# Fetching the next batch's node features and first adjacency tiles during the last attention layer, with the wait for the output store deferred

A Trainium2 kernel in raw Bass, reviewed for correctness before it was run.

## The reference

~~~python
import numpy as np
import jax
import jax.numpy as jnp
def _softmax(x, axis=-1):
    return jax.nn.softmax(x, axis=axis)
def _gelu(x):
    return jax.nn.gelu(x, approximate=True)
def _silu(x):
    return jax.nn.silu(x)
def _sigmoid(x):
    return jax.nn.sigmoid(x)
def _layernorm(x, axis=-1, eps=1e-5):
    m = jnp.mean(x, axis=axis, keepdims=True)
    v = jnp.var(x, axis=axis, keepdims=True)
    return (x - m) / jnp.sqrt(v + eps)
def _scatter_add(tgt, idx, src, axis=0):
    return tgt.at[idx].add(src)
def _segment_sum(src, seg, n):
    return jax.ops.segment_sum(src, seg, n)
kernel_name = 'mk_adj_resnorm_d4_adj_64_50afb9'
def setup_inputs(seed: int = 0):
    np.random.seed(seed)
    _w = jnp.asarray
    def _rec_inputs():
        import jax
        import jax.numpy as jnp
        _gk = jax.random.key(seed)
        x = -0.000929 + 1 * jax.random.normal(jax.random.fold_in(_gk, 1), (8, 2048, 64), jnp.float32)
        _a = jax.random.bernoulli(jax.random.fold_in(_gk, 2), 0.0078125, (8, 2048, 2048))
        _a = jnp.logical_or(_a, jnp.eye(2048, dtype=bool))
        adj = _a.astype(jnp.int32)
        return x, adj
    x, adj = _rec_inputs()
    def _L0_gnn_setup():
        import jax, jax.numpy as jnp
        import numpy as np
        B, N, F_IN, F_OUT = (8, 2048, 64, 64)
        ALPHA = 0.2
        NEG_INF = -9000000000000000.0
        LN_EPS = 1e-05
        key = jax.random.key(seed)
        ks = jax.random.split(key, 6)
        h = jax.random.normal(ks[0], (B, N, F_IN), dtype=jnp.float32)
        adj = jax.random.randint(ks[1], (B, N, N), 0, 2).astype(jnp.int32)
        adj = jnp.maximum(adj, jnp.eye(N, dtype=jnp.int32)[None])
        W = jax.random.normal(ks[2], (F_IN, F_OUT), dtype=jnp.float32) * 0.1
        a = jax.random.normal(ks[3], (2 * F_OUT,), dtype=jnp.float32) * 0.1
        W_res = jax.random.normal(ks[4], (F_IN, F_OUT), dtype=jnp.float32) * 0.1
        gamma = jnp.ones((F_OUT,), dtype=jnp.float32)
        beta = jnp.zeros((F_OUT,), dtype=jnp.float32)
        return {'h': h, 'adj': adj, 'W': W, 'a': a, 'W_res': W_res, 'gamma': gamma, 'beta': beta}
    _L0_gnn_all = _L0_gnn_setup()
    _L0_gnn_in = {k: v for k, v in _L0_gnn_all.items() if k in ('W', 'a', 'W_res', 'gamma', 'beta', )}
    del _L0_gnn_all
    def _L1_gnn_setup():
        import jax, jax.numpy as jnp
        import numpy as np
        NEG_BIG = -9000000000000000.0
        key = jax.random.key(seed)
        ks = jax.random.split(key, 6)
        B, N, C, F = (4, 4096, 64, 64)
        x = jax.random.normal(ks[0], (B, N, C), dtype=jnp.float32)
        adj = jax.random.randint(ks[1], (B, N, N), 0, 2, dtype=jnp.int32)
        W1 = jax.random.normal(ks[2], (C, F), dtype=jnp.float32) * (1.0 / np.sqrt(C))
        b1 = jnp.zeros((F,), dtype=jnp.float32)
        a1 = jax.random.normal(ks[3], (F,), dtype=jnp.float32) * (1.0 / np.sqrt(F))
        ba1 = jnp.zeros((1,), dtype=jnp.float32)
        a2 = jax.random.normal(ks[4], (F,), dtype=jnp.float32) * (1.0 / np.sqrt(F))
        ba2 = jnp.zeros((1,), dtype=jnp.float32)
        return {'x': x, 'adj': adj, 'W1': W1, 'b1': b1, 'a1': a1, 'ba1': ba1, 'a2': a2, 'ba2': ba2}
    _L1_gnn_all = _L1_gnn_setup()
    _L1_gnn_in = {k: v for k, v in _L1_gnn_all.items() if k in ('W1', 'b1', 'a1', 'ba1', 'a2', 'ba2', )}
    del _L1_gnn_all
    def _L2_gnn_setup():
        import jax, jax.numpy as jnp
        import numpy as np
        import math
        B, N, D, O, H = (2, 3072, 64, 64, 4)
        key = jax.random.key(seed)
        ks = jax.random.split(key, 8)
        x = jax.random.normal(ks[0], (B, N, D), dtype=jnp.float32)
        edge_index = jax.random.randint(ks[1], (B, N, N), 0, 2, dtype=jnp.int32)
        s = 1.0 / math.sqrt(D)
        Wv = jax.random.uniform(ks[2], (H, D, O), jnp.float32, -s, s)
        bv = jax.random.uniform(ks[3], (H, O), jnp.float32, -s, s)
        Wq = jax.random.uniform(ks[4], (H, D, O), jnp.float32, -s, s)
        bq = jax.random.uniform(ks[5], (H, O), jnp.float32, -s, s)
        Wk = jax.random.uniform(ks[6], (H, D, O), jnp.float32, -s, s)
        bk = jax.random.uniform(ks[7], (H, O), jnp.float32, -s, s)
        return {'x': x, 'edge_index': edge_index, 'Wv': Wv, 'bv': bv, 'Wq': Wq, 'bq': bq, 'Wk': Wk, 'bk': bk}
    _L2_gnn_all = _L2_gnn_setup()
    _L2_gnn_in = {k: v for k, v in _L2_gnn_all.items() if k in ('Wv', 'bv', 'Wq', 'bq', 'Wk', 'bk', )}
    del _L2_gnn_all
    def _L3_gnn_setup():
        import jax, jax.numpy as jnp
        import numpy as np
        B, N, D = (4, 4096, 64)
        key = jax.random.key(seed)
        k1, k2, k3 = jax.random.split(key, 3)
        x = jax.random.normal(k1, (B, N, D), dtype=jnp.float32)
        adj = jax.random.randint(k2, (B, N, N), 0, 2, dtype=jnp.int32)
        beta = jax.random.uniform(k3, (1,), dtype=jnp.float32)
        bias = jnp.array([1e-07], dtype=jnp.float32)
        return {'x': x, 'adj': adj, 'beta': beta, 'bias': bias}
    _L3_gnn_all = _L3_gnn_setup()
    _L3_gnn_in = {k: v for k, v in _L3_gnn_all.items() if k in ('beta', 'bias', )}
    del _L3_gnn_all
    return {
        "x": x,
        "adj": adj,
        "L0_gnn_W": _L0_gnn_in["W"],
        "L0_gnn_a": _L0_gnn_in["a"],
        "L0_gnn_W_res": _L0_gnn_in["W_res"],
        "L0_gnn_gamma": _L0_gnn_in["gamma"],
        "L0_gnn_beta": _L0_gnn_in["beta"],
        "L1_gnn_W1": _L1_gnn_in["W1"],
        "L1_gnn_b1": _L1_gnn_in["b1"],
        "L1_gnn_a1": _L1_gnn_in["a1"],
        "L1_gnn_ba1": _L1_gnn_in["ba1"],
        "L1_gnn_a2": _L1_gnn_in["a2"],
        "L1_gnn_ba2": _L1_gnn_in["ba2"],
        "L2_gnn_Wv": _L2_gnn_in["Wv"],
        "L2_gnn_bv": _L2_gnn_in["bv"],
        "L2_gnn_Wq": _L2_gnn_in["Wq"],
        "L2_gnn_bq": _L2_gnn_in["bq"],
        "L2_gnn_Wk": _L2_gnn_in["Wk"],
        "L2_gnn_bk": _L2_gnn_in["bk"],
        "L3_gnn_beta": _L3_gnn_in["beta"],
        "L3_gnn_bias": _L3_gnn_in["bias"],
    }
def reference(x, adj, L0_gnn_W, L0_gnn_a, L0_gnn_W_res, L0_gnn_gamma, L0_gnn_beta, L1_gnn_W1, L1_gnn_b1, L1_gnn_a1, L1_gnn_ba1, L1_gnn_a2, L1_gnn_ba2, L2_gnn_Wv, L2_gnn_bv, L2_gnn_Wq, L2_gnn_bq, L2_gnn_Wk, L2_gnn_bk, L3_gnn_beta, L3_gnn_bias):
    import jax
    import jax.numpy as jnp
    def _L0_gnn_ref(h, adj, W, a, W_res, gamma, beta):
        import jax, jax.numpy as jnp
        import numpy as np
        B, N, F_IN, F_OUT = (8, 2048, 64, 64)
        ALPHA = 0.2
        NEG_INF = -9000000000000000.0
        LN_EPS = 1e-05
        Wh = h @ W
        src = Wh @ a[:F_OUT]
        dst = Wh @ a[F_OUT:]
        e = jax.nn.leaky_relu(src[:, :, None] + dst[:, None, :], ALPHA)
        e = jnp.where(adj > 0, e, NEG_INF)
        attention = jax.nn.softmax(e, axis=-1)
        h_prime = jnp.einsum('bij,bjf->bif', attention, Wh)
        h_prime = h_prime + h @ W_res
        h_prime = jax.nn.elu(h_prime)
        mean = jnp.mean(h_prime, axis=-1, keepdims=True)
        var = jnp.var(h_prime, axis=-1, keepdims=True)
        return (h_prime - mean) * jax.lax.rsqrt(var + LN_EPS) * gamma + beta
    def _L1_gnn_ref(x, adj, W1, b1, a1, ba1, a2, ba2):
        import jax, jax.numpy as jnp
        import numpy as np
        NEG_BIG = -9000000000000000.0
        seq_fts = jnp.einsum('bnc,cf->bnf', x, W1) + b1
        f1 = seq_fts @ a1 + ba1[0]
        f2 = seq_fts @ a2 + ba2[0]
        logits = f1[:, None, :] + f2[:, :, None]
        logits = jax.nn.leaky_relu(logits, negative_slope=0.01)
        attention = jnp.where(adj > 0, logits, jnp.float32(NEG_BIG))
        coefs = jax.nn.softmax(attention, axis=1)
        ret = jnp.einsum('bij,bjf->bif', coefs, seq_fts)
        return jax.nn.elu(ret)
    def _L2_gnn_ref(x, edge_index, Wv, bv, Wq, bq, Wk, bk):
        import jax, jax.numpy as jnp
        import numpy as np
        import math
        B, N, D, O, H = (2, 3072, 64, 64, 4)
        dk = jnp.asarray(math.sqrt(x.shape[-1]), x.dtype)
        v = jnp.einsum('bnd,hdo->bhno', x, Wv) + bv[None, :, None, :]
        q = jnp.einsum('bnd,hdo->bhno', x, Wq) + bq[None, :, None, :]
        k = jnp.einsum('bnd,hdo->bhno', x, Wk) + bk[None, :, None, :]
        scores = jnp.einsum('bhno,bhmo->bhnm', q, k) / dk
        scores = jax.nn.leaky_relu(scores, 0.2)
        mask = -10000000000.0 * (1.0 - edge_index.astype(scores.dtype))
        scores = scores + mask[:, None, :, :]
        prop = jax.nn.softmax(scores, axis=-1)
        feats = jnp.einsum('bhnm,bhmo->bhno', prop, v)
        out = jnp.mean(feats, axis=1)
        return jax.nn.leaky_relu(out, 0.2)
    def _L3_gnn_ref(x, adj, beta, bias):
        import jax, jax.numpy as jnp
        import numpy as np
        B, N, D = (4, 4096, 64)
        norm2 = jnp.linalg.norm(x, ord=2, axis=2, keepdims=True)
        dots = jnp.einsum('bnd,bmd->bnm', x, x)
        denom = jnp.einsum('bni,bmi->bnm', norm2, norm2) + bias
        cos = beta * (dots / denom)
        mask = (1.0 - adj.astype(x.dtype)) * -1000000000.0
        P = jax.nn.softmax(cos + mask, axis=1)
        return jnp.einsum('bnm,bmd->bnd', P, x)
    x = _layernorm(x + _L0_gnn_ref(x, adj, L0_gnn_W, L0_gnn_a, L0_gnn_W_res, L0_gnn_gamma, L0_gnn_beta), axis=-1)
    x = _layernorm(x + _L1_gnn_ref(x, adj, L1_gnn_W1, L1_gnn_b1, L1_gnn_a1, L1_gnn_ba1, L1_gnn_a2, L1_gnn_ba2), axis=-1)
    x = _layernorm(x + _L2_gnn_ref(x, adj, L2_gnn_Wv, L2_gnn_bv, L2_gnn_Wq, L2_gnn_bq, L2_gnn_Wk, L2_gnn_bk), axis=-1)
    x = _layernorm(x + _L3_gnn_ref(x, adj, L3_gnn_beta, L3_gnn_bias), axis=-1)
    return x
_drawn_inputs = setup_inputs
def setup_inputs(seed=0):
    import zlib
    import numpy as np
    out = dict(_drawn_inputs(seed))
    spreads = {'L0_gnn_gamma': (1.0, 0.2), 'L0_gnn_beta': (0.0, 0.1), 'L1_gnn_b1': (0.0, 0.1)}
    factors = {'L2_gnn_Wq': 4.607, 'L2_gnn_bq': 8.0, 'L2_gnn_Wk': 4.546, 'L2_gnn_bk': 64.0}
    for name, (base, spread) in spreads.items():
        noise = np.random.default_rng([zlib.crc32(name.encode()), seed]).standard_normal(out[name].shape)
        drawn = base * np.exp(spread * noise) if base else spread * noise
        out[name] = jnp.asarray(drawn.astype(out[name].dtype))
    for name, factor in factors.items():
        out[name] = (out[name] * factor).astype(out[name].dtype)
    return out
~~~

## The kernel before

This version passed the check below.

Parts that the change does not touch are left out, as marked.

~~~python
from contextlib import ExitStack
import concourse.bass as bass
from concourse import mybir
F32 = mybir.dt.float32
BF16 = mybir.dt.bfloat16
I32 = mybir.dt.int32
ALU = mybir.AluOpType
ACT = mybir.ActivationFunctionType
AX = mybir.AxisListType.X
P = 128
BANK = 512
NO_EDGE = 9.0e15
LOWEST = -3.0e38
GAT_SLOPE = 0.2
COL_SLOPE = 0.01
EPS = 1e-5
HEADS = 4
def build(nc, x, adj, w0, w0_t, a0, gamma, beta, w1, w1_t, b1, a1, ba1, a2, ba2,
          wv, bv, wq, bq, wk, bk, cos_beta, cos_bias, out):
    B, N, D = x.shape
    T = N // P
    GROUP = BANK // P
    G = T // GROUP
    HALF = N // 2
    C = HEADS * D
    assert D * 2 == P and T == GROUP * G and N == 4 * BANK
    ctx = ExitStack()
    with ctx:
        def sb(name, shape, dt=F32):
            return ctx.enter_context(nc.sbuf_tensor(name, shape, dt))
        def sem(name):
            return ctx.enter_context(nc.semaphore(name))
# ... lines 33 to 86 left out
        lines = probs
        twice = probs[:, 0, :].rearrange("p (t e) -> p t e", t=T)
        halves = probs[:, 0, :]
        norm_row = probs[:, 1, :]
        v_norm = folded_in[:, 0:GROUP * D].rearrange("p (s d) -> p s d", s=GROUP)
        recips = relus[:, :, :].rearrange("p a b -> p (a b)").rearrange("p (s n) -> p s n", s=2)
        tmp_a = relus[:, 0, :].rearrange("p (t d) -> p t d", t=T)
        tmp_b = relus[:, 1, :].rearrange("p (t d) -> p t d", t=T)
        diag = relus[:, 2:4, :].rearrange("p a b -> p (a b)")
        q_k = (q_hh, q_mm, q_hl, k_hm, k_lh)
        q_k_other = (relus[:, 2, :].bitcast(BF16), relus[:, 3, :].bitcast(BF16),
                     v_head[:, :, :].rearrange("p t d -> p (t d)").bitcast(BF16), more_qk[0], more_qk[1])
        line_cols = probs[:, 1, :].bitcast(BF16).rearrange("p (r t c) -> p r t c", r=2, t=T)
        ps = ctx.enter_context(nc.psum_tensor("ps", [P, 8 * BANK], F32))
        S0, T0, O0, F0, C0 = 0, N, N + 2 * BANK, N + 3 * BANK, N
        r_scores = sem("r_scores")
        r_relu = sem("r_relu")
        r_scaled = sem("r_scaled")
        r_shift = sem("r_shift")
        r_probs = sem("r_probs")
        r_turned = sem("r_turned")
        r_evac_dve = sem("r_evac_dve")
        r_evac_act = sem("r_evac_act")
        r_product = sem("r_product")
        r_prod_out = sem("r_prod_out")
        r_folded = sem("r_folded")
        r_inv = sem("r_inv")
        r_mixed = sem("r_mixed")
        r_lrn = sem("r_lrn")
        landed = sem("landed")
        zeroed = sem("zeroed")
        made = sem("made")
        loads = [
            (w0_sb[0:D, 0:2 * D], w0), (w1_sb[0:D, 0:D], w1), (wv_sb[0:D, :], wv),
            (wq_sb[0:D, :, 0:D], wq), (wq_sb[0:D, :, D:P], wq),
            (wk_sb[0:D, :, 0:D], wk), (wk_sb[0:D, :, D:P], wk),
            (w0t_sb[:, :], w0_t), (w1t_sb[:, :], w1_t),
            (a_cols[:, 0:2], a0), (a_cols[:, 2:3], a1), (a_cols[:, 3:4], a2), (b1_col[:, :], b1.rearrange("a d -> d a")),
            (ba_cols[:, 0:1], ba1.to_broadcast([P, 1])), (ba_cols[:, 1:2], ba2.to_broadcast([P, 1])),
            (b1_row[:, :], b1.to_broadcast([P, D])), (bv_row[:, :], bv.to_broadcast([P, C])),
            (gamma_row[:, :], gamma.to_broadcast([P, D])), (beta_row[:, :], beta.to_broadcast([P, D])),
            (bq_col[0:D, :], bq), (bq_col[D:P, :], bq), (bk_col[0:D, :], bk), (bk_col[D:P, :], bk),
            (cos_cols[:, 0:1], cos_beta.to_broadcast([P, 1])), (cos_cols[:, 1:2], cos_bias.to_broadcast([P, 1])),
        ]
        with nc.Block() as block:
            @block.sync
            def _(sp):
                sp.wait_ge(zeroed, 7)
                for dst, src in loads:
                    sp.dma_start(dst, src).then_inc(landed, 16)
            @block.gpsimd
            def _(pool):
                for t in (w0_sb, w1_sb, wv_sb, wq_sb, wk_sb, ident, line_bias):
                    pool.memset(t[:], 0.0).then_inc(zeroed, 1)
                pool.memset(ones[:], 1.0)
                pool.memset(plus_half[:], 0.5)
                pool.wait_ge(zeroed, 7)
                pool.affine_select(out=ident[:], in_=ident[:], compare_op=ALU.not_equal, fill=1.0, base=0,
                                   pattern=[[-1, P]], channel_multiplier=1).then_inc(made, 1)
            @block.vector
            def _(dve):
                dve.wait_ge(made, 1)
                dve.tensor_copy(ident_b[:], ident[:]).then_inc(made, 1)
                dve.wait_ge(landed, 16 * len(loads))
                dve.tensor_copy(b1_wide[:], b1_col[:].to_broadcast([D, P])).then_inc(made, 1)
                dve.tensor_scalar(bq_col[:], bq_col[:], float(D) ** -0.5, None, ALU.mult).then_inc(made, 1)
            @block.tensor
            def _(pe):
                pe.wait_ge(made, 4)
                pe.wait_ge(landed, 16 * len(loads))
                for c, wt in enumerate((w0t_sb, w1t_sb)):
                    pe.matmul(ps[0:D, 2 * c:2 * c + 2], wt[:], a_cols[:, 2 * c:2 * c + 2],
                              start=True, stop=True).then_inc(made, 1)
                for c in range(2):
                    pe.matmul(ps[:, BANK + c:BANK + c + 1], b1_wide[:], a_cols[:, 2 + c:3 + c],
                              start=True, stop=True).then_inc(made, 1)
            @block.scalar
            def _(act):
# ... lines 165 to 172 left out
        def wait_apart(eng, semaphore, value):
            if eng.engine not in bounds:
                bounds[eng.engine] = eng.alloc_register(f"bound_{len(bounds)}")
            bound = bounds[eng.engine]
            eng.reg_mov(bound, value)
            eng.wait_ge(made, 1)
            eng.wait_ge(semaphore, bound)
        x_landed = sem("x_landed")
        adj_landed = [sem(f"adj_landed{s}") for s in range(2)]
        adj_used = sem("adj_used")
        def adj_rows(sp, b, tile, slot):
            rows = adj.rearrange("b (t p) j -> b t p j", p=P)
            sp.dma_start(adj_in[:, slot, :], rows[b, tile]).then_inc(adj_landed[slot], 16)
        def load(b):
            with nc.Block() as block:
                @block.sync
                def _(sp):
                    sp.dma_start(nodes[:], x[b].rearrange("(t p) d -> p t d", p=P)).then_inc(x_landed, 16)
                    for slot in range(2):
                        adj_rows(sp, b, slot, slot)
                    wait_apart(sp, x_landed, b * 16 + 16)
        def load_adjacency(sp, b):
            with sp.Fori(1, T // 2) as pair:
                for slot in range(2):
                    sp.wait_ge(adj_used, b * T + pair * 2 + (slot - 1))
                    adj_rows(sp, b, pair * 2 + slot, slot)
        def make_mask(dve, b, g, k):
            dve.wait_ge(adj_landed[k % 2], b * (8 * T) + g * (8 * GROUP) + 16 * (k // 2 + 1))
            dve.tensor_scalar(mask[:, g * GROUP + k, :], adj_in[:, k % 2, :], 1.0, NO_EDGE,
                              ALU.subtract, ALU.mult).then_inc(adj_used, 1)
        doubled = sem("doubled")
        xt_ready = sem("xt_ready")
        xt_copied = sem("xt_copied")
        def transpose_nodes(turn):
            with nc.Block() as block:
                @block.gpsimd
                def _(pool):
                    pool.tensor_scalar(twice[:, :, D:P], nodes[:], 1.0, 0.0, ALU.mult, ALU.add).then_inc(doubled, 1)
                @block.vector
                def _(dve):
                    dve.tensor_copy(twice[:, :, 0:D], nodes[:]).then_inc(doubled, 1)
                    for q in (1, 3):
                        dve.wait_ge(xt_ready, turn * 4 + q + 1)
                        dve.tensor_copy(feat_t[:, q * BANK:(q + 1) * BANK], ps[:, q * BANK:(q + 1) * BANK])
                @block.tensor
                def _(pe):
                    pe.wait_ge(doubled, turn * 2 + 2)
                    for t in range(T):
                        mm = pe.transpose(ps[:, t * P:(t + 1) * P], twice[:, t, :], ident[:])
                        if t % 4 == 3:
                            mm.then_inc(xt_ready, 1)
                @block.scalar
                def _(act):
                    for q in (0, 2):
                        act.wait_ge(xt_ready, turn * 4 + q + 1)
                        act.activation(feat_t[:, q * BANK:(q + 1) * BANK], ps[:, q * BANK:(q + 1) * BANK], ACT.Copy)
        v_ready = sem("v_ready")
        line_step = sem("line_step")
        cols_zeroed = sem("cols_zeroed")
        cols_turned = sem("cols_turned")
        def node_operands(turn, layer):
            weights, stride, at = ((w0_sb, 2 * P, 2 * D), (w1_sb, P, D))[layer]
            with nc.Block() as block:
                @block.gpsimd
                def _(pool):
                    zero = line_cols[:, :, :, :].rearrange("p r t c -> p (r t c)").bitcast(F32)
                    pool.memset(zero, 0.0).then_inc(cols_zeroed, 1)
                    wait_apart(pool, cols_zeroed, turn * 3 + 1)
                    pool.memset(line_cols[:, 0, :, 3:6], 1.0).then_inc(cols_zeroed, 1)
                    pool.memset(line_cols[:, 1, :, 0:3], 1.0).then_inc(cols_zeroed, 1)
                @block.tensor
                def _(pe):
# ... lines 245 to 247 left out
                    mm.then_inc(v_ready, 1)
                    pe.wait_ge(cols_zeroed, turn * 3 + 3)
                    pe.wait_ge(line_step, turn * 8 + 8)
                    for r in range(2):
                        for t in range(T):
# ... lines 253 to 256 left out
                def _(dve):
                    products = ps[:, 0:T * stride].rearrange("p (t c) -> p t c", t=T)
                    dve.wait_ge(v_ready, turn + 1)
                    for r in range(2):
                        dve.tensor_scalar(line[:, r, :], products[:, :, at + r], line_bias[:, 2 * layer + r:2 * layer + r + 1],
                                          None, ALU.add).then_inc(line_step, 1)
                    if layer == 0:
                        dve.tensor_copy(mixed[:], products[:, :, D:2 * D]).then_inc(line_step, 1)
                        dve.tensor_copy(v_head[:], products[:, :, 0:D])
                    else:
                        dve.tensor_tensor(v_head[:], products[:, :, 0:D], b1_row[:].unsqueeze(1).to_broadcast([P, T, D]),
                                          ALU.add).then_inc(line_step, 1)
                    dve.wait_ge(line_step, turn * 8 + 3)
                    dve.wait_ge(cols_zeroed, turn * 3 + 3)
                    def parts(n):
                        dve.tensor_copy(line_cols[:, 0, :, n], line_hi[:, 0, :])
                        return dve.tensor_copy(line_cols[:, 1, :, 3 + n], line_hi[:, 1, :])
                    for n in range(2):
                        dve.tensor_copy(line_hi[:], line[:]).then_inc(line_step, 1)
                        dve.wait_ge(line_step, turn * 8 + (4 + 2 * n))
                        parts(n)
                        dve.tensor_tensor(line[:], line[:], line_hi[:], ALU.subtract).then_inc(line_step, 1)
                        dve.wait_ge(line_step, turn * 8 + (5 + 2 * n))
                    dve.tensor_copy(line_cols[:, 0, :, 2], line[:, 0, :])
                    dve.tensor_copy(line_cols[:, 1, :, 5], line[:, 1, :]).then_inc(line_step, 1)
                    wait_apart(dve, cols_turned, turn * 2 + 2)
                    dve.tensor_copy(k_hm[:], ps[:, HALF:N].bitcast(BF16))
                @block.scalar
                def _(act):
                    act.wait_ge(cols_turned, turn * 2 + 1)
                    act.activation(q_hh[:], ps[:, 0:HALF].bitcast(BF16), ACT.Copy)
        values_ready = sem("values_ready")
# ... lines 289 to 363 left out
        def copy_piece(act, pieces, head, t, first):
# ... lines 365 to 369 left out
            act.activation(piece[:, 1, :], ps[:, F0 + 3 * P:F0 + 4 * P], ACT.Identity,
                           bias=bk_col[:, head:head + 1]).then_inc(piece_copied, 1)
        def split_piece(pool, pieces, t, first):
            step = pieces * 4 + t * 4
            wait_apart(pool, piece_copied, pieces + t + 1)
            if not first:
                wait_apart(pool, piece_put, pieces + t)
            for n in range(2):
                pool.tensor_scalar(parts[:, n, :, :], piece[:], 1.0, 0.0, ALU.mult, ALU.add).then_inc(piece_split, 1)
                wait_apart(pool, piece_split, step + (2 * n + 1))
                pool.tensor_tensor(parts[:, 2, :, :] if n == 1 else piece[:], piece[:], parts[:, n, :, :],
                                   ALU.subtract).then_inc(piece_split, 1)
                if n == 0:
                    wait_apart(pool, piece_split, step + 2)
        def put_piece(dve, pieces, operands, t):
            hh, mm, hl, hm, lh = operands
# ... lines 386 to 396 left out
        def attention_rows(turn, passes, vals, weight, loading=None, following=None):
            n0 = turn * T
            p0 = turn * (T // 2)
            head, operands, pieces = following or (None, None, None)
            def groups(eng, body):
                body(0, True, False)
                with eng.Fori(1, G - 1) as g:
                    body(g, False, False)
                body(G - 1, False, True)
            with nc.Block() as block:
                if loading is not None:
                    @block.sync
                    def _(sp):
                        load_adjacency(sp, loading)
                if following:
                    @block.gpsimd
                    def _(pool):
                        split_piece(pool, pieces, 0, True)
                        with pool.Fori(1, T) as t:
                            split_piece(pool, pieces, t, False)
                @block.tensor
                def _(pe):
                    def scores(g, k, hf, free):
                        if not free:
                            pe.wait_ge(r_scaled, n0 * 2 + g * (2 * GROUP) + (2 * k + hf - 1))
                        tile = g * GROUP + k
                        if hf == 0 and loading is not None:
                            pe.wait_ge(adj_used, loading * T + g * GROUP + (k + 1))
                        for q in range(2):
                            col = hf * HALF + q * BANK
# ... lines 427 to 430 left out
                            mm = pe.matmul(dst, ident_b[:], mask[:, tile, col:col + BANK],
                                           start=False, stop=True)
                        mm.then_inc(r_scores, 1)
                    def transposes(g, k, chunks, first):
# ... lines 435 to 553 left out
                def _(dve):
                    def leaky(g, k, hf, free):
# ... lines 556 to 562 left out
                        if hf == 1:
                            dve.wait_ge(r_scaled, n0 * 2 + g * (2 * GROUP) + (2 * k + 2))
                            dve.tensor_reduce(shift[:, k % 2:k % 2 + 1], rowmax[:, k % 2, 0:2], AX, ALU.max,
                                              negate=True).then_inc(r_shift, 1)
                    def evacuate(g, k, c, first):
                        dve.wait_ge(r_turned, n0 * 4 + g * (4 * GROUP) + (4 * k + c + 1))
# ... lines 569 to 572 left out
                    def mix(g, s):
# ... lines 574 to 579 left out
                        prod = ps[:, F0:F0 + 2 * P].rearrange("p (k h d) -> p k d h", k=2, h=2)
                        dve.tensor_reduce(part[:, s], prod, AX, ALU.add).then_inc(r_mixed, 1)
                        dve.wait_ge(r_inv, pair + 1)
                        dve.wait_ge(r_mixed, p0 + g * 2 + (s + 1))
                        dve.tensor_tensor(part[:, s], part[:, s], zs.unsqueeze(2).to_broadcast([P, 2, D]),
                                          ALU.mult).then_inc(r_inv, 1)
                        dst = mixed[:, bass.ds(tile, 2), :]
                        dve.wait_ge(r_inv, pair + 2)
# ... lines 588 to 606 left out
                    for k in range(2):
                        for hf in range(2):
                            leaky(0, k, hf, True)
                        if k == 0 and loading is not None:
                            make_mask(dve, loading, 0, 2)
                    groups(dve, body)
                    if following:
# ... lines 614 to 618 left out
        c_relu = sem("c_relu")
        c_ln = sem("c_ln")
        c_recip = sem("c_recip")
        c_cos = sem("c_cos")
        c_scaled = sem("c_scaled")
        c_shift = sem("c_shift")
        c_probs = sem("c_probs")
        c_inv = sem("c_inv")
        c_values = sem("c_values")
        c_product = sem("c_product")
        c_prod_out = sem("c_prod_out")
        c_folded = sem("c_folded")
        def attention_columns(b, cosine):
            turn = b * 2 + (1 if cosine else 0)
            n0 = turn * T
            UNITS = 4 if cosine else 2
            u0 = b * (6 * T) + (2 * T if cosine else 0)
            def groups(eng, body):
                body(0, True, False)
                with eng.Fori(1, G - 1) as g:
                    body(g, False, False)
                body(G - 1, False, True)
            with nc.Block() as block:
                @block.tensor
                def _(pe):
                    def edges(dst, tile, i0, first_in_bank):
                        for u in range(4):
                            mm = pe.matmul(dst[:, u * P:(u + 1) * P], mask[:, i0 + u, bass.ds(tile * P, P)],
                                           ident_b[:], start=(first_in_bank and u == 0),
                                           stop=(u == 3), skip_group_check=True)
                        return mm
                    def scores(g, k, unit, first):
                        tile = g * GROUP + k
                        n = UNITS * k + unit
                        started = not (first and n < 2)
                        if started and cosine:
                            pe.wait_ge(c_cos, b * (4 * T) + g * (4 * GROUP) + (n - 1))
                        elif started:
                            pe.wait_ge(c_scaled, u0 + g * (UNITS * GROUP) + (n - 1))
                        if cosine:
                            dst = ps[:, S0 + (unit % 2) * BANK:S0 + (unit % 2 + 1) * BANK]
                            for i, (a, c) in enumerate(((q_hh, k_hm), (q_mm, k_hm), (q_hl, k_lh))):
# ... lines 661 to 701 left out
                    for c in range(2 * GROUP):
                        if c % GROUP == 0:
                            pe.wait_ge(c_prod_out, turn * 2 + c // GROUP + 1)
                        mm = pe.transpose(ps[:, c * P:(c + 1) * P], halves[:, c * P:(c + 1) * P], ident[:])
                    mm.then_inc(c_folded, 1)
# ... lines 707 to 744 left out
                def _(dve):
                    def normalize(g, k):
# ... lines 747 to 750 left out
                        dve.tensor_scalar(v_norm[:, k, :], v_head[:, tile, :], inv[:, bass.ds(tile, 1)], None,
                                          ALU.mult).then_inc(c_values, 1)
                    def times_recip(g, k, unit):
                        bank = S0 + (unit % 2) * BANK
                        dve.wait_ge(c_scores, u0 + g * (4 * GROUP) + (4 * k + unit + 1))
                        dve.scalar_tensor_tensor(probs_t[:, k, unit * BANK:(unit + 1) * BANK], ps[:, bank:bank + BANK],
                                                 cos_cols[:, 0:1], recips[:, k % 2, unit * BANK:(unit + 1) * BANK],
                                                 ALU.mult, ALU.mult).then_inc(c_cos, 1)
                    def add_mask(g, k, unit):
                        bank = S0 + HALF + (unit % 2) * BANK
# ... lines 761 to 770 left out
                    def body(g, first, last):
                        for k in range(GROUP):
                            if not first:
                                dve.wait_ge(c_product, n0 + g * GROUP + (k - 3))
                            if cosine:
# ... lines 776 to 782 left out
                                for unit in (2, 3):
                                    add_mask(g, k, unit)
                            else:
                                for unit in (0, 1):
                                    leaky(g, k, unit)
                            dve.wait_ge(c_scaled, u0 + g * (UNITS * GROUP) + UNITS * (k + 1))
                            dve.tensor_reduce(shift[:, k % 2:k % 2 + 1], rowmax[:, k % 2, 0:UNITS], AX, ALU.max,
                                              negate=True).then_inc(c_shift, 1)
                            if k > 0:
                                normalize(g, k - 1)
                            elif not first:
                                normalize(g - 1, GROUP - 1)
                    groups(dve, body)
                    normalize(G - 1, GROUP - 1)
                    dve.wait_ge(c_folded, turn + 1)
                    for bank in range(2):
                        dve.tensor_copy(mixed[:, 8 * bank:8 * bank + 8, :].rearrange("p (h u) d -> p h u d", h=2),
                                        ps[:, bank * BANK:(bank + 1) * BANK].rearrange("p (u h d) -> p h u d", u=4, h=2))
        done = [sem(f"done{h}") for h in range(2)]
        stored = sem("stored")
        PER_NORM = 12
        def half(v, h):
            tiles = slice(h * T // 2, (h + 1) * T // 2)
            return v[:, tiles] if len(v.shape) == 2 else v[:, tiles, :]
        def all_rows(v):
            return v.unsqueeze(2).to_broadcast([P, T // 2, D])
        def layer_norm(dve, act, at, src, scratch, dst):
            halves_of = [[half(v, h) for v in (src, scratch, dst, stat_a, stat_b, root)] for h in range(2)]
            if dve is not None:
                for h, (src, scratch, dst, mean, var, r) in enumerate(halves_of):
                    dve.wait_ge(done[h], at)
                    dve.tensor_reduce(mean, src, AX, ALU.add).then_inc(done[h], 1)
                for h, (src, scratch, dst, mean, var, r) in enumerate(halves_of):
                    dve.wait_ge(done[h], at + 1)
                    dve.tensor_scalar(mean, mean, 1.0 / D, None, ALU.mult).then_inc(done[h], 1)
                for h, (src, scratch, dst, mean, var, r) in enumerate(halves_of):
                    dve.wait_ge(done[h], at + 2)
                    dve.tensor_tensor(src, src, all_rows(mean), ALU.subtract).then_inc(done[h], 1)
            if act is not None:
                for h, (src, scratch, dst, mean, var, r) in enumerate(halves_of):
                    act.wait_ge(done[h], at + 3)
                    act.activation(scratch, src, ACT.Square).then_inc(done[h], 1)
            if dve is not None:
                for h, (src, scratch, dst, mean, var, r) in enumerate(halves_of):
                    dve.wait_ge(done[h], at + 4)
                    dve.tensor_reduce(var, scratch, AX, ALU.add).then_inc(done[h], 1)
                    dve.wait_ge(done[h], at + 5)
                    dve.tensor_scalar(var, var, 1.0 / D, EPS, ALU.mult, ALU.add).then_inc(done[h], 1)
            if act is not None:
                for h, (src, scratch, dst, mean, var, r) in enumerate(halves_of):
# ... lines 833 to 836 left out
            if dve is not None:
                for h, (src, scratch, dst, mean, var, r) in enumerate(halves_of):
                    dve.wait_ge(done[h], at + 8)
                    dve.scalar_tensor_tensor(r, mean, -0.5, mean, ALU.mult, ALU.mult).then_inc(done[h], 1)
                    dve.wait_ge(done[h], at + 9)
                    dve.tensor_tensor(r, r, var, ALU.mult).then_inc(done[h], 1)
                    dve.wait_ge(done[h], at + 10)
                    dve.scalar_tensor_tensor(r, r, 1.5, mean, ALU.add, ALU.mult).then_inc(done[h], 1)
                    dve.wait_ge(done[h], at + 11)
                    dve.tensor_tensor(dst, src, all_rows(r), ALU.mult).then_inc(done[h], 1)
            return at + PER_NORM
        def elu(dve, act, at, first_layer):
            halves_of = [[half(v, h) for v in (mixed, tmp_a, tmp_b)] for h in range(2)]
            if dve is not None:
                for h, (src, low, high) in enumerate(halves_of):
                    if not first_layer:
                        dve.wait_ge(done[h], at)
                    dve.tensor_scalar(low, src, 0.0, None, ALU.min).then_inc(done[h], 1)
            if act is not None:
                for h, (src, low, high) in enumerate(halves_of):
# ... lines 857 to 860 left out
            if dve is not None:
                for h, (src, low, high) in enumerate(halves_of):
                    dve.wait_ge(done[h], at + 2)
                    dve.scalar_tensor_tensor(low, low, -1.0, high, ALU.add, ALU.add).then_inc(done[h], 1)
            return at + 3
        STEPS = (3 + PER_NORM + 2 + 1 + PER_NORM, 3 + 1 + PER_NORM, 1 + 1 + PER_NORM, 1 + PER_NORM)
        PER_BATCH = sum(STEPS)
        def finish_layer(b, layer):
# ... lines 869 to 871 left out
            def steps(dve, act):
                at = base
                if layer == 0:
                    at = elu(dve, act, at, True)
                    at = layer_norm(dve, act, at, tmp_a, tmp_b, tmp_a)
                    if dve is not None:
                        for h in range(2):
                            A = half(tmp_a, h)
                            dve.wait_ge(done[h], at)
                            dve.tensor_tensor(A, A, G4, ALU.mult).then_inc(done[h], 1)
                        for h in range(2):
                            A = half(tmp_a, h)
                            dve.wait_ge(done[h], at + 1)
                            dve.tensor_tensor(A, A, B4, ALU.add).then_inc(done[h], 1)
                    at = at + 2
                elif layer == 1:
                    at = elu(dve, act, at, False)
                elif layer == 2:
                    if dve is not None:
                        for h in range(2):
                            H = half(mixed, h)
                            dve.scalar_tensor_tensor(half(tmp_a, h), H, GAT_SLOPE, H, ALU.mult, ALU.max).then_inc(done[h], 1)
                    at = at + 1
                if dve is not None:
                    for h in range(2):
                        if layer != 3:
                            dve.wait_ge(done[h], at)
                        dve.tensor_tensor(half(tmp_a, h), half(nodes, h), half(tmp_a if layer != 3 else mixed, h),
                                          ALU.add).then_inc(done[h], 1)
                return layer_norm(dve, act, at + 1, tmp_a, tmp_b, nodes)
            with nc.Block() as block:
                @block.vector
                def _(dve):
                    steps(dve, None)
                @block.scalar
                def _(act):
                    steps(None, act)
                if layer == 3:
                    @block.sync
                    def _(sp):
                        for h in range(2):
                            sp.wait_ge(done[h], base + STEPS[3])
                            sp.dma_start(out[b].rearrange("(t p) d -> p t d", p=P)[:, h * T // 2:(h + 1) * T // 2, :],
                                         half(nodes, h)).then_inc(stored, 16)
                        wait_apart(sp, stored, b * 32 + 32)
        n_step = sem("n_step")
        diag_made = sem("diag_made")
        row_made = sem("row_made")
        x_hi = sem("x_hi")
        x_rest = sem("x_rest")
        x_mid = sem("x_mid")
        def cosine_operands(b):
            lo, up = slice(0, D), slice(D, P)
            with nc.Block() as block:
                @block.scalar
                def _(act):
                    act.activation(tmp_a, nodes[:], ACT.Square).then_inc(n_step, 1)
                    act.activation(q_hh[:], feat_t[:], ACT.Copy).then_inc(x_hi, 1)
                    act.wait_ge(x_hi, b + 1)
# ... lines 931 to 939 left out
                def _(dve):
                    dve.wait_ge(n_step, b * 3 + 1)
                    dve.tensor_reduce(stat_a[:], tmp_a, AX, ALU.add).then_inc(n_step, 1)
                    dve.wait_ge(x_hi, b + 1)
                    dve.tensor_tensor(feat_t[:], feat_t[:], q_hh[:], ALU.subtract).then_inc(x_rest, 1)
# ... lines 945 to 947 left out
                    dve.tensor_tensor(diag.rearrange("p (t i) -> p t i", t=T), ident[:].unsqueeze(1).to_broadcast([P, T, P]),
                                      norms[:].unsqueeze(2).to_broadcast([P, T, P]), ALU.mult).then_inc(diag_made, 1)
                    dve.wait_ge(x_mid, b + 1)
                    dve.tensor_tensor(k_lh[lo, :], feat_t[lo, :], q_mm[lo, :], ALU.subtract)
                    dve.tensor_tensor(q_hl[up, :], feat_t[up, :], q_mm[up, :], ALU.subtract)
                @block.gpsimd
                def _(pool):
                    pool.tensor_scalar(v_head[:], nodes[:], 1.0, 0.0, ALU.mult, ALU.add)
                    pool.wait_ge(n_step, b * 3 + 2)
                    pool.tensor_tensor(norms[:], stat_a[:], plus_half[:], ALU.pow).then_inc(n_step, 1)
                @block.tensor
                def _(pe):
                    pe.wait_ge(diag_made, b + 1)
                    for q in range(4):
                        pe.matmul(ps[:, q * BANK:(q + 1) * BANK], ones[:], diag[:, q * BANK:(q + 1) * BANK],
                                  start=True, stop=True).then_inc(row_made, 1)
        with nc.Fori(0, B) as b:
            load(b)
            transpose_nodes(b * 4)
            node_operands(b * 2, 0)
            attention_rows(b * (1 + HEADS), [(q_hh, k_hm)], v_head, 1.0, loading=b)
            finish_layer(b, 0)
            transpose_nodes(b * 4 + 1)
            node_operands(b * 2 + 1, 1)
            attention_columns(b, False)
            finish_layer(b, 1)
            transpose_nodes(b * 4 + 2)
            head_values(b)
            first_head_operands(b)
            sets = (q_k, q_k_other)
            for h in range(HEADS):
                hh, mm, hl, hm, lh = sets[h % 2]
                following = None
                if h < HEADS - 1:
                    following = (h + 1, sets[(h + 1) % 2], (b * (HEADS - 1) + h) * T)
                attention_rows(b * (1 + HEADS) + (h + 1), [(hh, hm), (mm, hm), (hl, lh)],
                               values[:, :, h * D:(h + 1) * D], 1.0 / HEADS, following=following)
            finish_layer(b, 2)
            transpose_nodes(b * 4 + 3)
            cosine_operands(b)
            attention_columns(b, True)
            finish_layer(b, 3)
def kernel(x, adj, L0_gnn_W, L0_gnn_a, L0_gnn_W_res, L0_gnn_gamma, L0_gnn_beta, L1_gnn_W1, L1_gnn_b1, L1_gnn_a1,
           L1_gnn_ba1, L1_gnn_a2, L1_gnn_ba2, L2_gnn_Wv, L2_gnn_bv, L2_gnn_Wq, L2_gnn_bq, L2_gnn_Wk, L2_gnn_bk,
           L3_gnn_beta, L3_gnn_bias):
    import numpy as np
    import concourse.bacc as bacc
    from concourse.bass_utils import run_bass_kernel_spmd
    def flat(a):
        return np.ascontiguousarray(np.asarray(a))
    a0 = flat(L0_gnn_a)
    arrays = {
        "x": flat(x), "adj": flat(adj),
        "w0": np.concatenate([flat(L0_gnn_W), flat(L0_gnn_W_res)], axis=1),
        "w0_t": flat(flat(L0_gnn_W).T),
# ... lines 1003 to 1015 left out
    args = [nc.dram_tensor(f"in_{n}", a.shape, mybir.dt.from_np(a.dtype), kind="ExternalInput").ap()
            for n, a in arrays.items()]
    out = nc.dram_tensor("out", arrays["x"].shape, F32, kind="ExternalOutput").ap()
# ... lines 1019 to 1022 left out
~~~

## The change

The kernel used to begin each batch by loading the nodes and waiting for them, and to end it by waiting for the output store. This version loads the next batch's node features and its first two adjacency tiles while the cosine attention runs. The features land in a bfloat16 operand buffer that is idle at that time, viewed as fp32. The wait for the output store moves into the next batch's first attention layer, and a closing block drains the loads and stores still outstanding.

~~~diff
--- before.py
+++ after.py
@@ -95,8 +95,9 @@
         diag = relus[:, 2:4, :].rearrange("p a b -> p (a b)")
         q_k = (q_hh, q_mm, q_hl, k_hm, k_lh)
         q_k_other = (relus[:, 2, :].bitcast(BF16), relus[:, 3, :].bitcast(BF16),
                      v_head[:, :, :].rearrange("p t d -> p (t d)").bitcast(BF16), more_qk[0], more_qk[1])
+        x_in = more_qk[0][:, :].bitcast(F32).rearrange("p (t d) -> p t d", t=T)
         line_cols = probs[:, 1, :].bitcast(BF16).rearrange("p (r t c) -> p r t c", r=2, t=T)
         ps = ctx.enter_context(nc.psum_tensor("ps", [P, 8 * BANK], F32))
         S0, T0, O0, F0, C0 = 0, N, N + 2 * BANK, N + 3 * BANK, N
         r_scores = sem("r_scores")
@@ -115,8 +116,9 @@
         r_lrn = sem("r_lrn")
         landed = sem("landed")
         zeroed = sem("zeroed")
         made = sem("made")
+        stored = sem("stored")
         loads = [
             (w0_sb[0:D, 0:2 * D], w0), (w1_sb[0:D, 0:D], w1), (wv_sb[0:D, :], wv),
             (wq_sb[0:D, :, 0:D], wq), (wq_sb[0:D, :, D:P], wq),
             (wk_sb[0:D, :, 0:D], wk), (wk_sb[0:D, :, D:P], wk),
@@ -137,9 +139,9 @@
             @block.gpsimd
             def _(pool):
                 for t in (w0_sb, w1_sb, wv_sb, wq_sb, wk_sb, ident, line_bias):
                     pool.memset(t[:], 0.0).then_inc(zeroed, 1)
-                pool.memset(ones[:], 1.0)
+                pool.memset(ones[:], 1.0).then_inc(stored, 1)
                 pool.memset(plus_half[:], 0.5)
                 pool.wait_ge(zeroed, 7)
                 pool.affine_select(out=ident[:], in_=ident[:], compare_op=ALU.not_equal, fill=1.0, base=0,
                                    pattern=[[-1, P]], channel_multiplier=1).then_inc(made, 1)
@@ -182,16 +184,12 @@
         adj_used = sem("adj_used")
         def adj_rows(sp, b, tile, slot):
             rows = adj.rearrange("b (t p) j -> b t p j", p=P)
             sp.dma_start(adj_in[:, slot, :], rows[b, tile]).then_inc(adj_landed[slot], 16)
-        def load(b):
-            with nc.Block() as block:
-                @block.sync
-                def _(sp):
-                    sp.dma_start(nodes[:], x[b].rearrange("(t p) d -> p t d", p=P)).then_inc(x_landed, 16)
-                    for slot in range(2):
-                        adj_rows(sp, b, slot, slot)
-                    wait_apart(sp, x_landed, b * 16 + 16)
+        def begin_loads(sp, b):
+            sp.dma_start(x_in, x[b].rearrange("(t p) d -> p t d", p=P)).then_inc(x_landed, 16)
+            for slot in range(2):
+                adj_rows(sp, b, slot, slot)
         def load_adjacency(sp, b):
             with sp.Fori(1, T // 2) as pair:
                 for slot in range(2):
                     sp.wait_ge(adj_used, b * T + pair * 2 + (slot - 1))
@@ -202,16 +200,20 @@
                               ALU.subtract, ALU.mult).then_inc(adj_used, 1)
         doubled = sem("doubled")
         xt_ready = sem("xt_ready")
         xt_copied = sem("xt_copied")
-        def transpose_nodes(turn):
+        def transpose_nodes(turn, src, loads=None):
             with nc.Block() as block:
                 @block.gpsimd
                 def _(pool):
-                    pool.tensor_scalar(twice[:, :, D:P], nodes[:], 1.0, 0.0, ALU.mult, ALU.add).then_inc(doubled, 1)
+                    if loads is not None:
+                        wait_apart(pool, x_landed, loads * 16)
+                    pool.tensor_scalar(twice[:, :, D:P], src, 1.0, 0.0, ALU.mult, ALU.add).then_inc(doubled, 1)
                 @block.vector
                 def _(dve):
-                    dve.tensor_copy(twice[:, :, 0:D], nodes[:]).then_inc(doubled, 1)
+                    if loads is not None:
+                        wait_apart(dve, x_landed, loads * 16)
+                    dve.tensor_copy(twice[:, :, 0:D], src).then_inc(doubled, 1)
                     for q in (1, 3):
                         dve.wait_ge(xt_ready, turn * 4 + q + 1)
                         dve.tensor_copy(feat_t[:, q * BANK:(q + 1) * BANK], ps[:, q * BANK:(q + 1) * BANK])
                 @block.tensor
@@ -407,8 +409,9 @@
                 if loading is not None:
                     @block.sync
                     def _(sp):
                         load_adjacency(sp, loading)
+                        wait_apart(sp, stored, loading * 32 + 1)
                 if following:
                     @block.gpsimd
                     def _(pool):
                         split_piece(pool, pieces, 0, True)
@@ -627,9 +630,9 @@
         c_values = sem("c_values")
         c_product = sem("c_product")
         c_prod_out = sem("c_prod_out")
         c_folded = sem("c_folded")
-        def attention_columns(b, cosine):
+        def attention_columns(b, cosine, load_next=None):
             turn = b * 2 + (1 if cosine else 0)
             n0 = turn * T
             UNITS = 4 if cosine else 2
             u0 = b * (6 * T) + (2 * T if cosine else 0)
@@ -638,8 +641,12 @@
                 with eng.Fori(1, G - 1) as g:
                     body(g, False, False)
                 body(G - 1, False, True)
             with nc.Block() as block:
+                if load_next is not None:
+                    @block.sync
+                    def _(sp):
+                        begin_loads(sp, load_next)
                 @block.tensor
                 def _(pe):
                     def edges(dst, tile, i0, first_in_bank):
                         for u in range(4):
@@ -798,9 +805,8 @@
                     for bank in range(2):
                         dve.tensor_copy(mixed[:, 8 * bank:8 * bank + 8, :].rearrange("p (h u) d -> p h u d", h=2),
                                         ps[:, bank * BANK:(bank + 1) * BANK].rearrange("p (u h d) -> p h u d", u=4, h=2))
         done = [sem(f"done{h}") for h in range(2)]
-        stored = sem("stored")
         PER_NORM = 12
         def half(v, h):
             tiles = slice(h * T // 2, (h + 1) * T // 2)
             return v[:, tiles] if len(v.shape) == 2 else v[:, tiles, :]
@@ -895,9 +901,9 @@
                 if dve is not None:
                     for h in range(2):
                         if layer != 3:
                             dve.wait_ge(done[h], at)
-                        dve.tensor_tensor(half(tmp_a, h), half(nodes, h), half(tmp_a if layer != 3 else mixed, h),
+                        dve.tensor_tensor(half(tmp_a, h), half(x_in if layer == 0 else nodes, h), half(tmp_a if layer != 3 else mixed, h),
                                           ALU.add).then_inc(done[h], 1)
                 return layer_norm(dve, act, at + 1, tmp_a, tmp_b, nodes)
             with nc.Block() as block:
                 @block.vector
@@ -912,9 +918,8 @@
                         for h in range(2):
                             sp.wait_ge(done[h], base + STEPS[3])
                             sp.dma_start(out[b].rearrange("(t p) d -> p t d", p=P)[:, h * T // 2:(h + 1) * T // 2, :],
                                          half(nodes, h)).then_inc(stored, 16)
-                        wait_apart(sp, stored, b * 32 + 32)
         n_step = sem("n_step")
         diag_made = sem("diag_made")
         row_made = sem("row_made")
         x_hi = sem("x_hi")
@@ -960,19 +965,22 @@
                     pe.wait_ge(diag_made, b + 1)
                     for q in range(4):
                         pe.matmul(ps[:, q * BANK:(q + 1) * BANK], ones[:], diag[:, q * BANK:(q + 1) * BANK],
                                   start=True, stop=True).then_inc(row_made, 1)
+        with nc.Block() as block:
+            @block.sync
+            def _(sp):
+                begin_loads(sp, 0)
         with nc.Fori(0, B) as b:
-            load(b)
-            transpose_nodes(b * 4)
+            transpose_nodes(b * 4, x_in, loads=b + 1)
             node_operands(b * 2, 0)
             attention_rows(b * (1 + HEADS), [(q_hh, k_hm)], v_head, 1.0, loading=b)
             finish_layer(b, 0)
-            transpose_nodes(b * 4 + 1)
+            transpose_nodes(b * 4 + 1, nodes[:])
             node_operands(b * 2 + 1, 1)
             attention_columns(b, False)
             finish_layer(b, 1)
-            transpose_nodes(b * 4 + 2)
+            transpose_nodes(b * 4 + 2, nodes[:])
             head_values(b)
             first_head_operands(b)
             sets = (q_k, q_k_other)
             for h in range(HEADS):
@@ -982,12 +990,19 @@
                     following = (h + 1, sets[(h + 1) % 2], (b * (HEADS - 1) + h) * T)
                 attention_rows(b * (1 + HEADS) + (h + 1), [(hh, hm), (mm, hm), (hl, lh)],
                                values[:, :, h * D:(h + 1) * D], 1.0 / HEADS, following=following)
             finish_layer(b, 2)
-            transpose_nodes(b * 4 + 3)
+            transpose_nodes(b * 4 + 3, nodes[:])
             cosine_operands(b)
-            attention_columns(b, True)
+            attention_columns(b, True, load_next=(b + 1) % B)
             finish_layer(b, 3)
+        with nc.Block() as block:
+            @block.sync
+            def _(sp):
+                sp.wait_ge(stored, B * 32 + 1)
+                sp.wait_ge(x_landed, (B + 1) * 16)
+                for slot in range(2):
+                    sp.wait_ge(adj_landed[slot], B * (8 * T) + 16)
 def kernel(x, adj, L0_gnn_W, L0_gnn_a, L0_gnn_W_res, L0_gnn_gamma, L0_gnn_beta, L1_gnn_W1, L1_gnn_b1, L1_gnn_a1,
            L1_gnn_ba1, L1_gnn_a2, L1_gnn_ba2, L2_gnn_Wv, L2_gnn_bv, L2_gnn_Wq, L2_gnn_bq, L2_gnn_Wk, L2_gnn_bk,
            L3_gnn_beta, L3_gnn_bias):
     import numpy as np
~~~

## The check

The check is the build for the chip, then a run in the instruction-level simulator with its race detector on. The run must end, and the outputs must be finite and agree with the reference within bounds. The ways it can end:

A. it passes
B. a data race: two accesses to the same memory (SBUF, PSUM or DRAM) that nothing orders, a PSUM bank conflict among them
C. a semaphore race: a wait that different increments can meet, or an increment or clear that is not ordered with a wait and can change what the wait sees
D. deadlock or hang: instructions wait on each other for ever, whether the build finds the cycle, the simulator stops, or the run times out
E. NaN or inf turns up in an output or on the way
F. wrong values: finite, but they differ from the reference by more than the check allows
G. a read of memory that was never written or still holds another tile's data, or an access out of bounds
H. the build refuses the kernel: no space, an operand or instruction that the hardware rules do not allow, or a check of the builder such as low-precision accumulation
I. the chip stops the program with an error

## The review, before the run

**The buffer behind `x_in`.** It is `more_qk[0]` viewed as fp32. Assuming [P, N] bf16 like the other operands, that gives 1024 words, or T·D = 16·64.
- Its other visible use is as the fourth operand of `q_k_other`, written while heads 0 and 2 run and read by PE in heads 1 and 3.
- The load is issued in the block of `attention_columns(b, True)`, several blocks after head 3. The previous version already relied on the block end to order engines: only SP waited for `x_landed`, and pool and DVE then read `nodes`.
- Visible cosine code uses `q_hh`, `q_mm`, `q_hl`, `k_hm`, `k_lh`, `relus` and `probs`, not `more_qk`.
- In the next batch, pool and DVE each run `wait_apart(..., x_landed, loads * 16)` before reading. DVE reads `x_in` again in `finish_layer(b, 0)`, long before head 0 of layer 2 overwrites it.

**`nodes` under the store.** The store of batch b stays in flight over the back edge. The next write of `nodes` is the last step of `finish_layer(b+1, 0)`. Before it, SP runs `wait_apart(sp, stored, loading * 32 + 1)` inside the layer-0 attention block, and that block's end orders DVE behind it. The layer-0 transpose and residual now read `x_in`, so nothing visible touches `nodes` in between.

**`stored` counts.** The `ones` memset gives 1 and each batch adds 2·16.
- Batch 0 waits for 1, batch 1 for 33, and the end for 8·32+1 = 257.
- Each bound equals the full total at that point, so no partial DMA count can meet it.
- The next stores are issued by SP after its own wait.
- Mixing one compute increment with DMA increments departs from the Trainium skill's DMA page, which advises a dedicated semaphore that starts at 0. The arithmetic still requires every increment.

**`x_landed` counts.** There is one load before the loop and one per batch. Batch b waits for 16(b+1), and the end waits for 9·16 = 144. The load for b+1 is issued blocks after both waits for b.

**`adj_landed` counts.** Each slot gets 8 loads per batch, or 128 = 8·T.
- Batch 0: 16 from the prologue plus 7·16 gives 128.
- The prefetch makes it 144, and batch 1's first wait is 128+16 = 144.
- The last trip reloads batch 0, giving 8·128+16 = 1040, which is the closing wait.

**Reuse of `adj_in`.** The slots are last read by `make_mask` in layer 0, and the prefetch comes in layer 3. In the next batch, `load_adjacency` starts at pair 1 and waits for `adj_used` ≥ b·T+1 and b·T+2, so prefetched tiles are not overwritten early. If a layer-2 buffer shares this space, it is finished by then.

**Deadlock.** SP's new wait depends on the `ones` memset and on stores already issued, and pool's and DVE's on loads already issued. No cycle appears.

**Index and build.** `load_next=(b + 1) % B` needs a remainder on a loop value, which the visible code has not used before. It stays within 0..7. The prologue passes the plain integer 0. No SBUF or semaphore is added; `stored` is only declared earlier. The widening bitcast follows the precedent of `line_cols`, and both DMA sides are fp32, so there is no cast.

**Numerics and initialisation.** The layer-0 residual adds the original x from `x_in`, and later layers use `nodes`. The DMA writes every word of `x_in` before the first read. PSUM use is unchanged.

**Least trusted place.** The runtime remainder in `(b + 1) % B` comes first, then the mixed increments on `stored`. The lifetime of `more_qk[0]` in the omitted lines follows. Nothing shown contradicts any of the three.

Chances: A 80%, B 4%, C 4%, D 2%, E 1%, F 2%, G 1%, H 5%, I 1%.

Forecast: A

## The result

The version passed the check.

## Why

The run ended, the race detector raised nothing and the outputs agreed. No run with a part left out is shown, so the slips described below are reasoned from the code and not run.

**`x_in` is filled while layer 3 runs.** The load targets `more_qk[0]`, which heads 1 and 3 read as an operand in layer 2. It is issued by `begin_loads(sp, load_next)` in the block of `attention_columns(b, True)`, several blocks later, and block ends separate the two. The old code relied on the same boundary: only SP waited for `x_landed`, and pool and DVE read `nodes` in the next block. Had the destination stayed `nodes`, the load would have raced with `finish_layer(b, 3)`, which still adds `nodes` and then writes its result there.

**Consumers of the load.** Pool and DVE both copy from `x_in`, and each executes `wait_apart(..., x_landed, loads * 16)` with `loads=b + 1`. One load precedes the loop and one is issued per trip, so batch b needs 16(b+1). With `loads=b`, batch 0 would wait for 0 and later batches for a total already reached, and the copies would race with the DMA.

**The store of `nodes`.** The store of batch b now crosses the back edge. In batch b+1 the next visible write of `nodes` is the end of `finish_layer(b+1, 0)`. SP has by then executed `wait_apart(sp, stored, loading * 32 + 1)` in the layer-0 attention block. The bound is the whole total: 1 from the `ones` memset plus 32 per earlier batch, so 33 in batch 1. A partial completion cannot meet it. With that wait and the block end behind it, the layer-norm write is ordered after the store's read.

**The residual of layer 0.** The operand became `half(x_in if layer == 0 else nodes, h)`. Left as `nodes`, batch 0 would read memory never written, and later batches would add the previous batch's output.

**Adjacency counts.** Each slot gets 8 increments of 16 per batch, or 128. After batch 0 and the prefetch a slot stands at 144, and batch 1's first wait in `make_mask` is 128+16 = 144. The in-loop loads start at pair 1 and wait for `adj_used` of b·T+1 and b·T+2, so a prefetched tile is not replaced before its mask is made.

**The last trip and the end.** `(b + 1) % B` reloads batch 0 on the last trip; without the remainder, that trip would index x[8] and adj[8], out of bounds. Nothing reads this extra load. The closing block waits for `stored` at 257, `x_landed` at 144 and each `adj_landed` at 1040, which are the full totals.

**Not settled.** The omitted lines hold the allocation of `more_qk` and `adj_in` and parts of the cosine and head code. That no other use overlaps the prefetch follows from the pass rather than from a printed line. The code does not say why the memset increments `stored`; one reading is that it keeps batch 0's wait from being a wait for 0. No timing is shown, so the amount of latency hidden is unknown.

## On a chip

The Trainium skill's "DMA: Bandwidth & Descriptors" asks that a DMA semaphore be dedicated and stand at 0 at its first DMA use. Here the `ones` memset has already raised `stored` to 1 when the first store is issued, and the simulator pass does not settle whether that matters on silicon. No chip run is shown.

## The review in hindsight

The forecast was right. It was decided by following the two moved waits to their new places: the store's wait now stands before the next visible write of `nodes`, and the load's wait stands on both engines that read `x_in`. The counts closed the rest, above all 144 against "128+16 = 144" and the closing 257, 144 and 1040.

One weakness is real but small. The review noted that `stored` departs from the advice of a dedicated semaphore starting at 0, and answered only that "the arithmetic still requires every increment". That settles which increments can meet the wait, but not the starting value, which remains a question for the chip. The remainder in `(b + 1) % B` was named as the place of least trust because nothing visible had used one on a loop value; the build accepted it and the simulated run was right.

## What to carry to other kernels

When a load is moved ahead of its loop trip, give it a buffer whose last reads and writes are already ordered before the issue, and check that its next write comes after the load's last consumer. Put the completion wait on every engine that reads it, or see that a block end orders that engine behind another engine's wait, and move every consumer, a late residual add included, to the new buffer.
When a store's wait is deferred past a back edge, find the next write of the stored buffer and check that the engine which makes that write is ordered behind the wait, with a bound equal to the full total issued so far.
Recount each semaphore over the prologue, a middle trip and the last trip, and drain the extra prefetch at the end.
